# A change to a kernel

A Trainium2 kernel in Tile. Each change is traced through the code before it is run; then its result is given, and at the end why.

## The inputs

The reference program's inputs, by name, type and shape:

~~~text
x: float32 [4096, 512]
adj: int32 [4096, 4096]
L0_gnn_W: float32 [8, 512, 64]
L0_gnn_a: float32 [8, 128, 1]
L1_gnn_W1: float32 [8, 512, 64]
L1_gnn_a1: float32 [8, 128]
L1_gnn_Wo: float32 [512, 512]
L1_gnn_ao: float32 [1024]
L1_gnn_lin1_w: float32 [512, 1024]
L1_gnn_lin1_b: float32 [1024]
L1_gnn_lin2_w: float32 [1024, 512]
L1_gnn_lin2_b: float32 [512]
~~~

## The kernel

This version passes the check below. Parts that the changes do not touch are left out, as marked.

~~~python
import heapq
import math
from contextlib import ExitStack
import concourse.bass as bass
import concourse.tile as tile
from concourse import mybir
from concourse.bass import ts
from concourse.masks import make_identity
from concourse._compat import with_exitstack
F32 = mybir.dt.float32
BF16 = mybir.dt.bfloat16
I32 = mybir.dt.int32
# ... lines 13 to 17 left out
PSUM = bass.MemoryType.PSUM
DRAM = bass.MemoryType.DRAM
P = 128
N = 4096
F = 512
NT = N // P
NB = 512
NBLK = N // NB
NJ = NB // P
FC = F // P
# ... lines 28 to 35 left out
HS = 8
DM = 64
HN = P // 2
GC = 6
GB = 5
KW = 512
FAR = -1e30
WIDE = 21
HD = DM + 1
DB = 2
DW = 4
# ... lines 47 to 50 left out
RATE = 0.00195312 / (sum((i + 1) ** -0.5 for i in range(N)) / N) ** 2
# ... lines 52 to 62 left out
class Part:
    def __init__(self, t):
# ... lines 65 to 70 left out
        while j < self.top:
            lim = min(self.top, (j // 1024 + 1) * 1024)
            lam, k = 0.0, j
            while k < lim:
# ... lines 75 to 82 left out
        lam = sum(rate(top, j) for j in range(N))
        k = 8
        while tail(lam, k) > 2e-6:
            k += 8
        self.k = k
        lams = [
            sum(rate(n, j) for n in range(top + h * HN, top + (h + 1) * HN) for j in range(N))
# ... lines 90 to 92 left out
        self.n = room(sum(lams))
# ... lines 94 to 96 left out
        assert self.off > 0 and self.chunks[0] + self.chunks[1] >= self.n
    def units(self):
# ... lines 99 to 101 left out
        for _ in range(steps - 1):
            assert a + size <= self.off and b - size >= self.chunks[0]
            out.append(([(a, size), (b - size, size)], list(range(size)), list(range(size, 2 * size))))
            a, b = a + size, b - size
        assert b - a <= GC
# ... lines 107 to 137 left out
):
# ... lines 139 to 142 left out
    const = ctx.enter_context(tc.tile_pool(name="const", bufs=1))
    dram = ctx.enter_context(tc.tile_pool(name="dram", bufs=1, space=DRAM))
    ident = const.tile([P, P], F32, name="ident")
    make_identity(nc, ident)
    ones = const.tile([P, P], F32, name="ones")
    nc.gpsimd.memset(ones, 1.0)
# ... lines 149 to 162 left out
    def row_of(rows, h, lo, n):
        flat = rows.rearrange("a b -> (a b)")
        return flat[h * N + lo : h * N + lo + n].partition_broadcast(P)
    def load_projection(pool, st, w, a):
# ... lines 167 to 171 left out
        with tc.tile_pool(name=f"wload_{st.name}", bufs=2) as wp:
# ... lines 173 to 181 left out
    def project(sb, ps, st, proj, src, t):
        w_sb, wa = proj
        hs, dm = st.heads, st.dim
        xt = sb.tile([P, FC, P], F32, name="xt")
        pt = ps.tile([P, FC, P], F32, name="pt")
        for c in range(FC):
            nc.tensor.transpose(pt[:, c, :], src[:, ts(c, P)], ident)
        nc.scalar.copy(xt, pt)
        ph = ps.tile([P, hs, dm], F32, name="ph")
        for c in range(FC):
            nc.tensor.matmul(ph, xt[:, c, :], w_sb[:, c], start=(c == 0), stop=(c == FC - 1))
        pa = ps.tile([P, 2, hs], F32, name="pa")
        for c in range(FC):
            nc.tensor.matmul(pa, xt[:, c, :], wa[:, c], start=(c == 0), stop=(c == FC - 1))
# ... lines 196 to 198 left out
        nc.scalar.copy(h_sb[:, :, :dm], ph)
# ... lines 200 to 202 left out
    def to_rows(sb, ps, cols, rows, hs):
        flat = cols.rearrange("p h t -> p (h t)")
        total = hs * NT
        for lo in range(0, total, P):
            n = min(P, total - lo)
            pr = ps.tile([P, P], F32, name="pr")
            nc.tensor.transpose(pr[:n, :], flat[:, lo : lo + n], ident)
            rsb = sb.tile([P, P], F32, name="rsb")
            nc.vector.tensor_copy(rsb[:n, :], pr[:n, :])
            nc.sync.dma_start(rows[lo : lo + n, :], rsb[:n, :])
    def row_shifts(st, first):
        hs = st.heads
        with tc.tile_pool(name=f"mx_{st.name}", bufs=1) as big, tc.tile_pool(
            name=f"mx2_{st.name}", bufs=2
        ) as sb, tc.tile_pool(name=f"mxp_{st.name}", bufs=2, space=PSUM) as ps:
# ... lines 218 to 265 left out
    def column_sums(pool, ps, st, hsb):
# ... lines 267 to 269 left out
        for lo in range(0, w, step):
            pc = ps.tile([P, step], F32, name="pc")
            for c in range(NT):
                nc.tensor.matmul(
                    pc, ones, hsb[:, c, lo : lo + step], start=(c == 0), stop=(c == NT - 1)
# ... lines 275 to 278 left out
        tiles = []
# ... lines 280 to 336 left out
    def heads_attention(st, first, nxt, proj_of, finish):
        hs, dm, w = st.heads, st.dim, st.width
        with ExitStack() as pools:
            big = pools.enter_context(tc.tile_pool(name=f"big_{st.name}", bufs=1))
            proj = load_projection(big, nxt, *proj_of)
# ... lines 342 to 344 left out
            ps = pools.enter_context(tc.tile_pool(name=f"ps_{st.name}", bufs=1, space=PSUM))
            hsb = load_h(big, st)
            cs = column_sums(big, ps, st, hsb).rearrange("p (h w) -> p h w", h=hs)
            for b in range(NBLK):
                masks = load_mask(sb, sb, b, first)
                num = big.tile([P, NJ, hs, w], F32, name="num")
                for h in range(hs):
# ... lines 352 to 364 left out
                    for j in range(NJ):
                        nc.tensor.transpose(po[:, j, :w], ot[:, ts(j, P)], ident[:w, :w])
                    nc.scalar.copy(num[:, :, h, :], po[:, :, :w])
                o = big.tile([P, NJ, F], F32, name="o")
                for j in range(NJ):
# ... lines 370 to 373 left out
                    nc.gpsimd.tensor_mul(fix, cs, none[:, :, None].to_broadcast([P, hs, w]))
# ... lines 375 to 377 left out
                    nc.gpsimd.tensor_mul(
                        o[:, j, :].rearrange("p (h o) -> p h o", h=hs),
                        nj[:, :, :dm],
                        rd[:, :, None].to_broadcast([P, hs, dm]),
                    )
                finish(sb, o, b)
                for j in range(NJ):
                    project(sb, ps, nxt, proj, o[:, j, :], b * NJ + j)
    def finish0(sb, o, b):
        for j in range(NJ):
            xr = sb.tile([P, F], F32, name="xr")
            nc.sync.dma_start(xr, x[ts(b * NJ + j, P), :])
            nc.gpsimd.tensor_add(o[:, j, :], o[:, j, :], xr)
        tiles = [o[:, j, :] for j in range(NJ)]
# ... lines 392 to 397 left out
    with tc.tile_pool(name="pre1", bufs=1) as big, tc.tile_pool(name="pre", bufs=3) as sb, \
            tc.tile_pool(name="prep", bufs=2, space=PSUM) as ps:
        proj = load_projection(big, st0, w0, a0)
        for t in range(NT):
            xr = sb.tile([P, F], F32, name="xr")
            nc.sync.dma_start(xr, x[ts(t, P), :])
            project(sb, ps, st0, proj, xr, t)
# ... lines 405 to 410 left out
    with tc.tile_pool(name="big_l2", bufs=1) as big, tc.tile_pool(name="sb_l2", bufs=2) as sb, \
            tc.tile_pool(name="wk_l2", bufs=2) as wk, \
            tc.tile_pool(name="acc_l2", bufs=1, space=PSUM) as pacc, \
            tc.tile_pool(name="ps_l2", bufs=1, space=PSUM) as ps:
# ... lines 415 to 423 left out
        nc.tensor.transpose(pb, l1b_r, ident[:HC, :HC])
# ... lines 425 to 428 left out
        for c in range(FC):
            for k in range(NT):
                nc.tensor.matmul(
                    pcs[:, c : c + 1], hsb[:, k, ts(c, P)], ones[:, :1],
# ... lines 433 to 436 left out
        for b in range(NBLK):
# ... lines 438 to 452 left out
            for i in range(G):
                nc.tensor.matmul(den, ones, total[:, i, :], start=(i == 0), stop=(i == G - 1))
# ... lines 455 to 477 left out
                xr = sb.tile([P, F], F32, name="xr")
# ... lines 479 to 509 left out
):
    nc = tc.nc
    pts = parts()
    for n, p in enumerate(pts):
        p.first = sum(q.n for q in pts[:n])
        p.at = sum(q.blocks for q in pts[:n])
    total = sum(p.n for p in pts)
    blocks_ = sum(p.blocks for p in pts)
# ... lines 518 to 520 left out
    const = ctx.enter_context(tc.tile_pool(name="sconst", bufs=1))
    layers = ctx.enter_context(ExitStack())
    lists_ = layers.enter_context(tc.tile_pool(name="slists", bufs=1, side="right"))
    dram = ctx.enter_context(tc.tile_pool(name="sdram", bufs=1, space=DRAM))
    nc.scalar.preload_act_table_set("natural_log_exp_and_others")
    ident = const.tile([P, P], F32, name="s_ident")
    make_identity(nc, ident)
    ident_b = const.tile([P, P], BF16, name="s_identb")
    nc.vector.tensor_copy(ident_b, ident)
    half_b = const.tile([P, P], BF16, name="s_halfb")
    nc.vector.tensor_scalar(half_b, ident, 0.5, None, op0=OP.mult)
    ones_w = const.tile([P, P], F32, name="s_ones")
    nc.gpsimd.memset(ones_w, 1.0)
    ones = ones_w[:, 0:1]
# ... lines 535 to 552 left out
    class Stage2:
        def __init__(self, name, heads, dim, dest_first):
            self.name, self.heads, self.dim, self.dest_first = name, heads, dim, dest_first
            self.row = F + heads if heads > 1 else F + 2
            self.part = HF + heads // 2
            self.wide = HF + heads
            self.table = dram.tile([N + 1, self.row], F32, name=f"table_{name}")
# ... lines 560 to 563 left out
            self.xparts = lists_.tile([P, FC, NT], F32, name=f"xparts_{name}")
# ... lines 565 to 568 left out
    def by_head(a):
        n = a.shape[-1] // HD * HD
        if len(a.shape) == 2:
# ... lines 572 to 612 left out
    def turn_in(sb, ps, st, src, t):
        pt = ps.tile([P, FC, P], F32, name="pt", tag="ph")
        for c in range(FC):
            nc.tensor.transpose(pt[:, c, :], src[:, ts(c, P)], ident)
        xt = sb.tile([P, FC, P], F32, name="xt")
        for c in range(FC):
            nc.scalar.activation(
                xt[:, c, :], pt[:, c, :], AF.Copy, accum_out=st.xparts[:, c, t : t + 1]
            )
        return xt
    def project_half(ps, st, columns, j, n=P):
        ph = ps.tile([P, st.wide], F32, name="ph")
        for c in range(FC):
            nc.tensor.matmul(ph[:n], columns(c), st.w[:, c, j], start=(c == 0), stop=(c == FC - 1))
        return ph
    def project_in(ps, st, columns, n=P):
        return [project_half(ps, st, columns, j, n) for j in range(2)]
    def part_out(st, hrow, ph, j, t, n=P):
        hs = st.heads
        part = HF + hs // 2 if hs > 1 else HF + j
        at = j * st.part if hs > 1 else 1 + j * HF
        nc.scalar.copy(hrow[:n, at : at + part], ph[:n, :part])
        if t < NT:
            m = hs // 2 if hs > 1 else 1 - j
            if m:
                nc.scalar.copy(st.s[:, t, j * m : (j + 1) * m], ph[:, st.wide - m :])
    def project_out(sb, st, halves, t, n=P):
        hs = st.heads
        hrow = sb.tile([P, F + HS], F32, name="hrow")[:n, : st.row]
        if hs == 1:
            nc.scalar.copy(hrow[:, 0:1], ones[:n])
        for j, ph in enumerate(halves):
            part = HF + hs // 2 if hs > 1 else HF + j
            at = j * st.part if hs > 1 else 1 + j * HF
            nc.scalar.copy(hrow[:, at : at + part], ph[:n, :part])
        nc.sync.dma_start(st.table[t * P : t * P + n, :], hrow)
        st.hrow = hrow
        if t < NT:
            for j, ph in enumerate(halves):
                m = hs // 2 if hs > 1 else 1 - j
                if m:
                    nc.scalar.copy(st.s[:, t, j * m : (j + 1) * m], ph[:, st.wide - m :])
    def split_s(sb, st, lo, n):
        shape = [P, n, 2, st.heads]
        s2 = sb.tile([P, 8, 2, HS], F32, name="s2")[:, :n, :, : st.heads]
        nc.vector.tensor_tensor(
            s2,
            st.s[:, lo : lo + n, None, :].to_broadcast(shape),
            half[:, None, :, None].to_broadcast(shape),
# ... lines 662 to 668 left out
    def row_of_s(diag, ps, st):
        per = min(st.heads, 4)
        for lo in range(0, st.heads, per):
            for h in range(per):
                nc.scalar.activation(diag[:, lo + h], ident, AF.Copy, scale=st.s[:, 0, lo + h : lo + h + 1])
            pr = ps.tile([P, 4, P], F32, name="pr", tag="ph")[:, :per]
            nc.tensor.matmul(pr, ones_w, diag[:, lo : lo + per], start=True, stop=True)
            nc.scalar.copy(st.s_row[:, lo : lo + per], pr)
    def project_mean(sb, ps, st, xsum, mrow):
        pm = ps.tile([P, FC], F32, name="pm", tag="ph")
# ... lines 679 to 682 left out
        for j, ph in enumerate(project_in(ps, st, lambda c: mean[:, c : c + 1], 1)):
            nc.scalar.copy(mrow[:, j * st.part : (j + 1) * st.part], ph[:1, : st.part])
    def mean_of_all_but(pool, ps, st, t):
        rest = pool.tile([P, 2, FC], F32, name="rest_mean")
        for i, (lo, hi) in enumerate(((0, t), (t + 1, NT))):
            if lo < hi:
                nc.vector.tensor_reduce(rest[:, i], st.xparts[:, :, lo:hi], AX.X, OP.add)
# ... lines 690 to 694 left out
        mrow = pool.tile([1, F + HS], F32, name="mrow")[:, : st.row]
        if st.heads == 1:
            nc.scalar.copy(mrow[:, 0:1], ones[:1])
        for j, ph in enumerate(halves):
            part = HF + st.heads // 2 if st.heads > 1 else HF + j
            at = j * st.part if st.heads > 1 else 1 + j * HF
            nc.scalar.copy(mrow[:, at : at + part], ph[:1, :part])
        return mrow
    def finish_mean(ps, st, mrow):
        lo = 0 if st.heads > 1 else 1
        mid = st.row // 2
        for a, b in ((lo, mid), (mid, st.row)):
            pm = ps.tile([P, st.wide], F32, name="ph")
# ... lines 708 to 710 left out
    def edge_constants(big):
# ... lines 712 to 737 left out
        before = big.tile([P, P], F32, name="before")
# ... lines 739 to 743 left out
        after = big.tile([P, P], F32, name="after")
# ... lines 745 to 755 left out
        def by_parts(name, of, rows=slice(0, P), rest=None):
            out_ = big.tile([P, len(pts)], F32, name=name)
            if rest is not None:
                nc.gpsimd.memset(out_, rest)
            v = 0
            while v < len(pts):
                e = v
                while e < len(pts) and of(pts[e]) == of(pts[v]):
                    e += 1
                nc.gpsimd.memset(out_[rows, v:e], float(of(pts[v])))
# ... lines 766 to 771 left out
        rooms = {
            "n": by_parts("room_n", lambda p: 2 * p.chunks[0] * P),
            "all": by_parts("room", lambda p: p.n * P),
# ... lines 775 to 777 left out
    class Clock:
# ... lines 779 to 783 left out
        def tick(self, cost):
            end = self.now + cost
            self.spare = min(self.spare + 1.5 * cost, 4.0)
            while True:
                if self.due and self.due[0][0] <= end:
                    at, _, fn, args = heapq.heappop(self.due)
# ... lines 790 to 799 left out
    def find_edges(big, sb, ps, pk, constants, clock, between):
        frac, places, iota_e, iota_k, row1, own_b, before, values, mids, ends_at, rooms = constants
# ... lines 802 to 813 left out
        while heavy or light:
            turns_ += heavy[:1] + light[:2]
            heavy, light = heavy[1:], light[2:]
        assert sorted(turns_) == list(range(nv))
        tiles = []
# ... lines 819 to 841 left out
        def fill(i):
# ... lines 843 to 846 left out
            for j in [a] + list(range((a // KW + 1) * KW, b, KW)):
                e, w = min(b, (j // KW + 1) * KW), j // KW
                out_ = key[:, j - w0_ : e - w0_]
                ways = [(half_b, sgs[pts[v].t, 0]), (ident_b, sgs[pts[v].t, 1])]
                for i_, (of, sg) in enumerate(ways):
                    nc.tensor.matmul(out_, of, sg[:, j % HW : j % HW + e - j], start=(i_ == 0), stop=False)
                nc.tensor.matmul(out_, places[:, w], frac[:, j % KW : j % KW + e - j], start=False, stop=True)
            clock.spare -= 1.29 * (b - a) / 1024
        def front(v, lst):
# ... lines 856 to 862 left out
            nc.scalar.activation(signs, lst, AF.Sign, bias=values["under"], accum_out=balance[:, 0:1])
            nc.scalar.activation(
                signs[:, :more], lst[:, :more], AF.Sign, bias=values["under"], accum_out=balance[:, 1:2]
            )
            nc.scalar.activation(qs[:, :wide], lst, AF.Identity, bias=values[2048.0], scale=2048.0)
# ... lines 868 to 887 left out
        def middle(v, qs, lim, off):
# ... lines 889 to 896 left out
            nc.scalar.activation(middles[:, v : v + 1], prs, AF.Identity, bias=lim[:, 0:1], scale=-2.0)
            nc.scalar.activation(qs[:, k:], prs, AF.Identity, bias=off, scale=-1.0)
# ... lines 899 to 901 left out
            nc.scalar.activation(far, iota_e[:, :wide], AF.Square, bias=middles[:, v : v + 1], scale=2.0)
# ... lines 903 to 905 left out
            shape = [P, 2, k + 1]
            nc.gpsimd.tensor_mul(q2, qs[:, None, :].to_broadcast(shape), half[:, :, None].to_broadcast(shape))
# ... lines 908 to 918 left out
        waiting, using, side, comparing = [], [], [], []
# ... lines 920 to 924 left out
        def back(v, rhs, rest, lo, per):
# ... lines 926 to 929 left out
            nc.tensor.matmul(
                pl, ident_b, own_b[:, None, kmax - k :].to_broadcast([P, m, k + 2]), start=True, stop=False
            )
            last = None
            for block, groups, chunks in blocks_in(p, lo, m):
                for of, w in ((rhs, k + 2), (rest, k + 1)):
# ... lines 936 to 938 left out
                    last = pl[:, chunks, :w], s1[:, ts(p.at + block, P)], of[:, groups, :w]
# ... lines 940 to 943 left out
        def settle(lo, hi):
            if lo == hi:
                return
            assert found.issuperset(range(lo, hi))
# ... lines 948 to 952 left out
        def settle_all():
            lo = settled[0]
            while lo < settled[1] and lo in found:
                lo += 1
            hi = settled[1]
            while hi > lo and hi - 1 in found:
# ... lines 959 to 965 left out
        def picks(v, lo, per, pl):
# ... lines 967 to 972 left out
            shape, cost = [P, m, k], 0.07 + m * k / 960
            nc.vector.tensor_tensor(
                sel, iota_k[:, lo : lo + m, : MORE + p.k], pl[:, :, k : k + 1].to_broadcast(shape), op=OP.is_equal
# ... lines 976 to 987 left out
        def step():
            one = side.pop(0)
            cost = next(one, None)
            if cost is not None:
                side.append(one)
                clock.tick(cost)
        def maxima(v, cand):
            p, at = pts[v], 0
            while done[0] < len(windows) and windows[done[0]][0] == v:
                i = done[0]
                _, w0_, a, b = windows[i]
# ... lines 999 to 1008 left out
                while signed and signed[0][0] <= i + 2:
                    sign(*signed.pop(0)[1:])
        def rounds(n, v, cand):
            p = pts[v]
            k, more = p.k, p.more
            size = cand.shape[1]
            skip = sum(n_ <= 8 for _, n_ in p.segs)
# ... lines 1016 to 1035 left out
        for g, (v, _, a, _) in enumerate(windows):
# ... lines 1037 to 1041 left out
        for t, h in [stream.pop(0) for _ in range(2)]:
# ... lines 1043 to 1055 left out
        for _ in range(2):
            load(*stream.pop(0))
        between(-1)
        while signed[0][0] <= 3:
# ... lines 1060 to 1062 left out
        for n, v in enumerate(turns_):
# ... lines 1064 to 1066 left out
            while len(lists) > 2 or any(8 * len(pts[q].segs) > 128 for q in lists if size > 128):
# ... lines 1068 to 1075 left out
        while side or clock.due or clock.idle:
# ... lines 1077 to 1082 left out
        assert settled[0] == settled[1]
# ... lines 1084 to 1089 left out
        pt = ps.tile([P, nv], F32, name="pt_n", tag="small")
        nc.tensor.matmul(pt[:1], ones, counts, start=True, stop=True)
        full = big.tile([1, nv], F32, name="full")
        nc.vector.tensor_tensor(full, pt[:1], rooms["all"][:1], op=OP.is_gt)
# ... lines 1094 to 1131 left out
    def both_runs(a, u, base=0):
        (one, n), (two, m) = u.runs
        assert n == m and two > one
# ... lines 1135 to 1141 left out
    def units_of(order):
        units = []
        for t in order:
# ... lines 1145 to 1159 left out
    class Attention:
        def __init__(self, st, gp, wk, pacc, ps, sb=None):
            self.st, self.gp, self.wk, self.pacc, self.ps, self.sb = st, gp, wk, pacc, ps, sb
            self.s, self.ls, self.acc, self.seen = {}, {}, {}, {}
        def gather(self, u):
            u.g = self.gp()
            if u.t == 0:
                nc.gpsimd.dma_start(
                    u.g[:, : u.n, : self.st.row],
# ... lines 1169 to 1171 left out
            for k, c in enumerate(u.chunks):
                nc.gpsimd.indirect_dma_start(
                    out=u.g[:, k, : self.st.row],
# ... lines 1175 to 1180 left out
        def spread(self, t):
            st, hs = self.st, self.st.heads
            base, n = parts_of(t)[0].first, sum(p.n for p in parts_of(t))
            for name, of in (("s", self.s), ("ls", self.ls)):
                of[t] = self.sb.tile([P, WIDE, hs], F32, name=f"{name}{hs}", tag=name, bufs=3)[:, :n]
            def scores(p, lo):
                pss = self.ps.tile([P, 20, 3, hs], F32, name="pss")
                m = min(20, p.n - lo)
                nc.tensor.matmul(
                    pss[:, :m], ident_b,
                    hole[:, p.first + lo : p.first + lo + m, :, None].to_broadcast([P, m, 3, hs]),
# ... lines 1192 to 1202 left out
            def collect(lo, pss):
                nc.vector.tensor_reduce(
                    self.s[t][:, lo : lo + pss.shape[1]], pss.rearrange("p m a h -> p m h a"), AX.X, OP.add
# ... lines 1206 to 1242 left out
        def scores(self, u):
# ... lines 1244 to 1248 left out
            d = by_head(u.g[:, : u.n])[:, :, :, DM] if hs > 1 else u.g[:, : u.n, F + 1 : self.st.row]
# ... lines 1250 to 1274 left out
        def weights_of_first(self, u):
            d = u.g[:, : u.n, F + 1]
            low = self.sb.tile([P, GC], F32, name="low", bufs=2)[:, : u.n]
            nc.scalar.activation(low, d, AF.Exp, scale=0.2)
            u.w = self.sb.tile([P, GC, P], F32, name="w0", bufs=2)
            for k in range(u.n):
                nc.scalar.activation(u.w[:, k], self.st.s_row[:, 0], AF.Exp, scale=0.8, bias=d[:, k : k + 1])
# ... lines 1282 to 1293 left out
        def add(self, u):
            self.scale(u)
            self.sum(u)
        def scale(self, u):
# ... lines 1298 to 1300 left out
            if u.first:
                left = [sum(p.chunks[h] for p in pts if p.t == u.t) for h in range(2)]
# ... lines 1303 to 1308 left out
            if whole_:
                k = n // 2
                assert u.slots == [list(range(k)), list(range(k, n))]
                shape = [P, 2, k, HN]
                nc.vector.tensor_tensor(
                    sm[:, :n].rearrange("p (g k) w -> p g k w", g=2),
                    iota_n.rearrange("p (g w) -> p g w", g=2)[:, :, None, :].to_broadcast(shape),
                    both_runs(nl, u)[:, :, :, None].to_broadcast(shape),
                    op=OP.is_equal,
                )
            for g, slots in enumerate(u.slots):
                of_g = iota_n[:, g * HN : (g + 1) * HN]
                if hs > 1 and slots and not whole_:
                    k, n_ = slots[0], len(slots)
                    c = u.chunks[k]
                    assert u.chunks[k : k + n_] == list(range(c, c + n_))
                    shape = [P, n_, HN]
                    nc.vector.tensor_tensor(
                        sm[:, at : at + n_],
                        of_g[:, None, :].to_broadcast(shape),
                        nl[:, c : c + n_, None].to_broadcast(shape),
# ... lines 1330 to 1341 left out
            if hs > 1:
                body = u.g[:, :n].rearrange("p n (h w) -> p (n h) w", w=HD)[:, :, :DM]
                wp = u.wp[:, :n].rearrange("p n h -> p (n h)")
                nc.vector.tensor_mul(body, body, wp[:, :, None].to_broadcast(body.shape))
        def sum(self, u):
            if u.t == 0:
                return self.add_first(u)
            hs, n, todo, sm = self.st.heads, u.n, u.todo, u.sm
            if u.first:
                self.acc[u.t] = self.pacc.tile([P, 2, F], F32, name="acc")
            acc, part = self.acc[u.t], self.st.part
            if hs > 1:
                halves = u.g[:, :n].rearrange("p n (j w) -> p (n j) w", j=2)
                ways = [(acc[:, j, :part], lambda k, j=j: halves[:, 2 * k + j]) for j in range(2)]
            else:
                ways = [
                    (acc[:, 0, : HF + 1], lambda k: u.g[:, k, : HF + 1]),
                    (acc[:, 1, 1 : HF + 1], lambda k: u.g[:, k, HF + 1 : F + 1]),
                ]
            for m in sorted({x[0] for x in todo}):
                for out_, rows in ways:
                    for i, g, k, slot, start, stop in todo:
                        if i == m:
                            nc.tensor.matmul(
                                out_[g * HN : (g + 1) * HN], sm[:, slot], rows(k), start=start, stop=stop
                            )
# ... lines 1368 to 1375 left out
        def normal(self, sb, t, o=None):
            if o is None:
                o = sb.tile([P, F], F32, name="o")
            acc, rd = self.acc.pop(t), self.st.rd[:, t]
            if self.st.heads > 1:
                shape = [P, 2, HS // 2, DM]
                nc.vector.tensor_tensor(
                    o.rearrange("p (j h w) -> p j h w", j=2, w=DM),
                    by_head(acc[:, :, : self.st.part])[:, :, :, :DM],
                    rd.rearrange("p (j h) -> p j h", j=2)[:, :, :, None].to_broadcast(shape),
# ... lines 1386 to 1392 left out
    class First:
        def __init__(self, at, sb, pacc, turns):
            self.at, self.st, self.sb, self.pacc, self.turns = at, at.st, sb, pacc, turns
            self.total = sb.tile([P, 2, at.st.part], F32, name="total0", bufs=1)
            self.rows, self.w, self.asked, self.made, self.sorted, self.summed = {}, {}, 0, 0, 0, 0
            self.step, self.since = -DW, {}
            self.acc = None
        def ask(self):
            while self.asked < min(self.summed + DW, NT):
                rows = self.rows[self.asked] = self.sb.tile([P, F + HS], F32, name="rows0", bufs=DW)
                nc.sync.dma_start(rows, self.st.table[ts(self.turns[self.asked], P), :])
                self.since[self.asked] = self.step
                self.asked += 1
        def make(self, step=0):
            b = self.made
            self.step = step
            if b == min(self.summed + DW, NT) or step - self.since[b] < REST:
                return
            self.made += 1
            rows = by_head(self.rows[b])
            d = rows[:, :, DM]
            d8 = self.sb.tile([P, HS], F32, name="d8", bufs=2)
            w = self.w[b] = self.sb.tile([P, HS, P], F32, name="w0", bufs=DW)
            nc.scalar.activation(d8, d, AF.Copy, scale=0.8)
            nc.scalar.activation(d, d, AF.Exp, scale=0.2)
            for h in range(HS):
                nc.scalar.activation(w[:, h], self.st.s_row[:, h], AF.Exp, scale=0.8, bias=d8[:, h : h + 1])
            for h in range(HS):
                nc.scalar.activation(rows[:, h, :DM], rows[:, h, :DM], AF.Copy, scale=rows[:, h, DM : DM + 1])
        def sort_out(self):
            b = self.sorted
            if b == self.made:
                return
            self.sorted += 1
            w = self.w[b]
            nc.vector.scalar_tensor_tensor(
                w, w, 1.0, mask0[:, self.turns[b], None, :].to_broadcast([P, HS, P]), op0=OP.max, op1=OP.mult
            )
        def add(self, n):
            acc = self.acc = self.pacc.tile([P, 2, F], F32, name="acc")
            lo, hi = self.summed, min(self.summed + n, self.sorted)
            self.summed = hi
            for b in range(lo, hi):
                rows, w = self.rows.pop(b), self.w.pop(b)
                for j in range(2):
                    for k in range(HS // 2):
                        h = j * HS // 2 + k
                        nc.tensor.matmul(
                            acc[:, j, k * HD : (k + 1) * HD], w[:, h], rows[:, h * HD : (h + 1) * HD],
                            start=(b == lo and k == 0), stop=(b == hi - 1 and k == HS // 2 - 1),
                        )
            self.begun = lo == 0
            self.ask()
        def take(self):
            if self.acc is None:
                return
            part = self.acc[:, :, : self.st.part]
            if self.begun:
                nc.vector.tensor_copy(self.total, part)
            else:
                nc.vector.tensor_add(self.total, self.total, part)
            self.acc = None
            if self.summed == NT:
                self.at.acc[0] = self.total
    def elu(sb, o):
        ex = sb.tile([P, F], F32, name="ex")
        nc.scalar.activation(ex, o, AF.Relu, scale=-1.0)
        nc.scalar.activation(ex, ex, AF.Exp, scale=-1.0)
        return lambda: nc.vector.scalar_tensor_tensor(o, ex, -1.0, o, op0=OP.add, op1=OP.max)
    def layernorm(sb, y):
        bs = sb.tile([P, 6], F32, name="bs")
        nc.vector.bn_stats(bs, y)
        mv = sb.tile([P, 2], F32, name="mv")
        nc.vector.bn_aggr(mv, bs)
        rs = sb.tile([P, 2], F32, name="rstd")
        lg, r = rs[:, 0:1], rs[:, 1:2]
        nc.scalar.activation(lg, mv[:, 1:2], AF.Ln, bias=eps)
        nc.scalar.activation(r, lg, AF.Exp, scale=-0.5)
        def rest():
            nc.vector.scalar_tensor_tensor(lg, mv[:, 1:2], EPS, r, op0=OP.add, op1=OP.mult)
            nc.vector.scalar_tensor_tensor(lg, lg, -0.5, r, op0=OP.mult, op1=OP.mult)
            nc.vector.scalar_tensor_tensor(r, lg, 1.5, r, op0=OP.add, op1=OP.mult)
            nc.vector.tensor_scalar(y, y, mv[:, 0:1], r, op0=OP.subtract, op1=OP.mult)
        return rest
    def heads_layer(gp, wk, sb, pp, st, nxt, fetch, finish, clear):
        many = [t for i in range(8) for t in (2 + i, NT // 2 - i)][: NT // 2 - 1]
        order = [t for pair in zip(range(NT - 1, NT // 2, -1), many) for t in pair] + [1]
        assert sorted(order) == list(range(1, NT))
        units = units_of(order)
        units[-1:] = units[-1].cut(units[-1].n - 2)
        units[:1] = units[0].cut(2)
        groups = [(1, 1), (2, 6), (8, 8), (16, 8), (24, 8)]
        with tc.tile_pool(name=f"ha_{st.name}", bufs=2, space=PSUM, reuse_waits="tile") as pacc, \
                tc.tile_pool(name=f"hp_{st.name}", bufs=1, space=PSUM, reuse_waits="tile") as one, \
                tc.tile_pool(name=f"hq_{st.name}", bufs=2, space=PSUM, reuse_waits="tile") as ps, \
                tc.manual_schedule():
# ... lines 1489 to 1496 stand in the diff
                at.gather(u)
            for t in order[:2]:
                extra[t] = fetch(t)
            for _ in range(DW):
                first.make()
                first.sort_out()
            first.add(DW)
            first.take()
            for t in order[:2]:
                at.spread(t)()
            at.weights(units[0])
            def divide_first():
                at.inverse(sb, 0)
                o = at.normal(sb, 0, spare())
                finish(o, 0, extra.pop(0))()
                return norm, 0, o, lambda: None
            def spare():
                return first.sb.tile([P, F + HS], F32, name="rows0", bufs=DW)[:, :F]
            def divide(t):
                at.inverse(sb, t)
                o = at.normal(sb, t)
# ... lines 1518 to 1524 stand in the diff
            def rows(t, halves):
                project_out(pp, nxt, halves, t)
                out_.add(t)
                if t == 0:
                    return row, 0
                lo, n = next((lo, n) for lo, n in groups if lo <= t < lo + n)
                return (split, lo, n) if out_.issuperset(range(lo, lo + n)) else None
            def row(t):
                row_of_s(first.sb.tile([P, HS, P], F32, name="w0", bufs=DW), ps, nxt)
            def split(lo, n):
                split_s(pp, nxt, lo, n)
            def run(of):
                mine = [way for way in ways if way[0] is of]
                for way in ([w for w in mine if w[1] != 0] or mine)[:1]:
                    ways.remove(way)
# ... lines 1540 to 1545 stand in the diff
                spread = None
# ... lines 1547 to 1563 stand in the diff
                        resting = i + 2
# ... lines 1565 to 1579 stand in the diff
                    ways.append(divide_first())
                if spread:
                    spread()
# ... lines 1583 to 1594 stand in the diff
    late = layers.enter_context(tc.tile_pool(name="late", bufs=1, side="right"))
    st0.s_row = st1.s_row = late.tile([P, HS, P], F32, name="s_row")
    with ExitStack() as pools:
        big = pools.enter_context(tc.tile_pool(name="eb", bufs=1))
        sb = pools.enter_context(tc.tile_pool(name="es", bufs=2))
        ps = pools.enter_context(tc.tile_pool(name="ep", bufs=1, space=PSUM))
        pp = pools.enter_context(tc.tile_pool(name="eq", bufs=2, space=PSUM))
        pk = pools.enter_context(tc.tile_pool(name="ek", bufs=2, space=PSUM))
        constants = edge_constants(big)
        clock = Clock()
        xsum = big.tile([P, F], F32, name="xsum")
        def weigh(steps, gap, lag):
            for i, make in enumerate(steps):
                clock.later(i * gap, lambda make=make: clock.later(lag, make()))
        xrs = {}
        def ask0(t):
            if t < NT:
                xrs[t] = sb.tile([P, F], F32, name="xr")
                nc.sync.dma_start(xrs[t], x[ts(t, P), :])
        def turn0(t):
            xr = xrs.pop(t)
            pt = pp.tile([P, FC, P], F32, name="pt", tag="ph")
            for c in range(FC):
                nc.tensor.transpose(pt[:, c, :], xr[:, ts(c, P)], ident)
            xt = sb.tile([P, FC, P], F32, name="xt")
            nc.scalar.copy(xt, pt)
            if t == 0:
                nc.gpsimd.tensor_copy(xsum, xr)
            elif t < NT - 1:
                nc.gpsimd.tensor_add(xsum, xsum, xr)
            if t == NT - 2:
                clock.idle.append((clock.now + 2.0, 2.3, mean_of_most, ()))
            ask0(t + 2)
            clock.idle.append((clock.now + 2.0, 1.95, half0, (t, xt, 0)))
        def mean_of_most():
            clock.mrow = sb.tile([1, F + HS], F32, name="mrow", bufs=1)[:, : st0.row]
            project_mean(sb, pp, st0, xsum, clock.mrow)
        def half0(t, xt, j):
            ph = project_half(pp, st0, lambda c: xt[:, c, :], j)
            clock.later(1.5, out0, t, ph, j)
            if j == 0:
                clock.idle.append((clock.now + 0.5, 1.95, half0, (t, xt, 1)))
        def out0(t, ph, j):
            if j == 0:
                clock.hrow = sb.tile([P, F + HS], F32, name="hrow")
            part_out(st0, clock.hrow, ph, j, t)
            if j == 0:
                return
            nc.sync.dma_start(st0.table[ts(t, P), :], clock.hrow)
            if t % 8 == 7:
                clock.later(0.5, split_s, sb, st0, t - 7, 8)
            if t == 0:
                clock.later(1.0, row_of_s, sb.tile([P, HS, P], F32, name="diag", bufs=1), pp, st0)
            if t == NT - 1:
                st0.hrow = clock.hrow
                clock.later(0.5, lambda: finish_mean(pp, st0, clock.mrow))
            else:
                clock.idle.append((clock.now, 0.95, turn0, (t + 1,)))
        def mask_of_0(c):
            raw = sb.tile([P, 8, P], I32, name="raw0", bufs=1)
            nc.sync.dma_start(raw, adj_t[c * 8 * P : (c + 1) * 8 * P, 0:P].rearrange("(c p) n -> p c n", p=P))
            clock.later(4.0, lambda: nc.vector.tensor_scalar(mask0[:, ts(c, 8)], raw, 0.5, None, op0=OP.is_gt))
        def between(n):
            if n in (6, 9, 12, 15):
                mask_of_0((n - 6) // 3)
            if n < 0:
                clock.later(5.0, weigh, load_projection(big, sb, st0, w0, a0), 1.4, 2.8)
                clock.later(12.0, ask0, 0)
                clock.later(12.0, ask0, 1)
                clock.idle.append((clock.now + 18.0, 0.95, turn0, (0,)))
            if n == 14:
                steps = load_projection(late, sb, st1, w1, a1)
                clock.later(20.0, weigh, steps, 4.0, 3.0)
            if n == 22:
                steps = load_projection(late, sb, st2, wo, ao)
                clock.later(20.0, weigh, steps, 4.0, 3.0)
        find_edges(big, sb, ps, pk, constants, clock, between)
    keep = ctx.enter_context(tc.tile_pool(name="lk", bufs=GT, reuse_waits="tile"))
    wk = ctx.enter_context(tc.tile_pool(name="lw", bufs=3, reuse_waits="tile"))
    sb = ctx.enter_context(tc.tile_pool(name="ls", bufs=2, reuse_waits="tile"))
    pp = layers.enter_context(tc.tile_pool(name="lp", bufs=2, side="right", reuse_waits="tile"))
    more = layers.enter_context(tc.tile_pool(name="lg", bufs=GB - GT, side="right", reuse_waits="tile"))
    whole = layers.enter_context(tc.tile_pool(name="lf", bufs=1, side="right", reuse_waits="tile"))
    turns = [0]
    def gp():
        turns[0] += 1
        return (keep if (turns[0] - 1) % GB < GT else more).tile([P, GC, F + HS], F32, name="g")
    def fetch0(t, xr=None):
        if xr is None:
            xr = sb.tile([P, F], F32, name="xr", bufs=3)
        nc.sync.dma_start(xr, x[ts(t, P), :])
        return xr
    def finish0(o, t, xr):
        nc.vector.tensor_add(o, o, xr)
        norm = layernorm(sb, o)
        def rest():
            norm()
            nc.sync.dma_start(x1_d[ts(t, P), :], o)
        return rest
    heads_layer(gp, wk, sb, pp, st0, st1, fetch0, finish0, True)
    heads_layer(gp, wk, sb, pp, st1, st2, lambda t, xr=None: None, lambda o, t, _: elu(sb, o), False)
    with tc.tile_pool(name="ta", bufs=2, space=PSUM, reuse_waits="tile") as pacc, \
            tc.tile_pool(name="tp", bufs=1, space=PSUM, reuse_waits="tile") as ps, tc.manual_schedule():
# ... lines 1698 to 1701 left out
        assert sorted(sum(blocks, [])) == list(range(NT))
        order = [t for block in blocks for t in block]
        units = units_of(order)
        units[:1] = units[0].cut(2)
        at = Attention(st2, lambda: keep.tile([P, GC, F + HS], F32, name="g"), wk, pacc, ps)
# ... lines 1707 to 1723 left out
        def turn(t, o):
            b = next(b for b, block in enumerate(blocks) if t in block)
            j, nb = blocks[b].index(t), len(blocks[b])
            if j == 0:
                while any(r[0] in firsts and r[1] == b - 2 for r in ready):
                    piece()
                hts[b] = big.tile([P, FC, NB], F32, name="sht", bufs=2)
            pt = ps.tile([P, FC, P], F32, name="pt")
            for c in range(FC):
                nc.tensor.transpose(pt[:, c, :], o[:, ts(c, P)], ident)
            nc.scalar.copy(hts[b][:, :, ts(j, P)], pt)
# ... lines 1735 to 1750 left out
        def piece():
            close()
            of, *what = ready.pop(0)
            of(*what)
        def close():
            while open_:
# ... lines 1757 to 1763 left out
        def left_sums(a11, a12, a21, a22, names, shape):
            s1_, s2_, s4_ = (big.tile(shape, F32, name=name) for name in names)
# ... lines 1766 to 1771 left out
        def right_sums(b11, b12, b21, b22, names, shape):
            t1_, t2_, t4_ = (big.tile(shape, F32, name=name) for name in names)
# ... lines 1774 to 1787 left out
        def quarters(a, b):
            wide = len(blocks[b]) * HN
            half_ = a.shape[1] // 2
# ... lines 1791 to 1825 left out
        def first1(b, ks, own):
            if ks[0] == 0:
                hids[b] = big.tile([P, HC, NB], F32, name="shid")
                shape = [P, 2, NB // 2]
# ... lines 1830 to 1853 left out
        def first3(b, ks, own):
# ... lines 1855 to 1857 left out
            def rest():
                _, c12, c21, c22 = own["hid"]
# ... lines 1860 to 1909 left out
        def second3(b, r, own):
# ... lines 1911 to 1913 left out
            def rest():
                xr = own[1].rearrange("p (j f) -> p j f", j=2)
                plus(own[0][:, HF:], own[0][:, HF:], y_[:, :HF])
                plus(xr, xr, x_[:, None, :HF].to_broadcast([P, 2, HF]))
# ... lines 1918 to 1932 left out
        for last, block in zip(blocks, blocks[1:]):
            chunks = sum(size_of(u) for u in units if u.t in block)
            pace.update((t, 4 * len(last) / chunks) for t in block)
        due, folded = 0.0, None
        for i, u in enumerate(units):
            if i == 2:
                pb = ps.tile([P, HC], F32, name="pt")
                nc.tensor.transpose(pb, l1b_r, ident[:HC, :HC])
                nc.vector.tensor_copy(l1b, pb)
            pos = order.index(u.t)
# ... lines 1943 to 1953 left out
            if u.first and pos > 0:
                at.inverse(sb, order[pos - 1])
# ... lines 1956 to 1959 left out
            if u.first and pos > 0:
                folded = order[pos - 1], fold(order[pos - 1])
            due = min(due + size_of(u) * pace[u.t], 5.0)
            while due >= 1 and ready:
# ... lines 1964 to 1967 left out
        at.inverse(sb, order[-1])
        turn(order[-1], fold(order[-1]))
# ... lines 1970 to 1972 left out
        pf = ps.tile([P, FC, P], F32, name="pt")
        nc.tensor.matmul(pf[:1, 0, 0:1], worst[:, 0:1], ones, start=True, stop=True)
        nc.vector.tensor_copy(flag, pf[:1, 0, 0:1])
        while ready:
# ... lines 1977 to 1986 left out
):
# ... lines 1988 to 1991 left out
    full = nc.values_load(flag[0:1, 0:1], min_val=0, max_val=P, skip_runtime_bounds_check_because="a sum of 128 zeros and ones")
    with tc.If(full > 0):
        dense_path(tc, x, adj, adj_t, *rest)
def kernel(**inputs):
# ... lines 1996 to 2016 left out
    for name, a in host.items():
        a = np.ascontiguousarray(a)
        arrays[f"in_{name}_dram"] = a
        args.append(
            nc.dram_tensor(f"in_{name}_dram", a.shape, mybir.dt.from_np(a.dtype), kind="ExternalInput").ap()
        )
    args.append(nc.dram_tensor("out_0_dram", (N, F), F32, kind="ExternalOutput").ap())
# ... lines 2024 to 2027 left out
~~~

## The check

Each version is built for the chip and then run in the instruction-level simulator with its race detector on. The run must end, and the outputs must be finite and agree with the reference within bounds. A version can fail by a data race, a semaphore race, a deadlock, NaN or inf, wrong values, a read of memory that it has not written, or a refusal by the build. The simulator fills memory that was never written with NaN and refuses most reads of bytes that still belong to an earlier tile. Tile gives a tile its slot at its first write; tiles of one tag take their slots in the order in which the code first writes them, while other ready work may be reordered; a deadlock over slots is found when the kernel is built.

## Change 1, to the kernel above

~~~diff
--- before.py
+++ after.py
@@ -1489,8 +1489,12 @@
             at = Attention(st, gp, wk, pacc, one, whole)
             extra = {}
             if clear:
-                for _ in range(GB):
-                    nc.vector.memset(gp().rearrange("p k f -> p (k f)").bitcast(BF16), 0.0)
+                for i in range(GB):
+                    g = gp().rearrange("p k f -> p (k f)")
+                    if i % 3:
+                        nc.vector.memset(g, 0.0)
+                    else:
+                        nc.scalar.activation(g, ones.to_broadcast(g.shape), AF.Copy, scale=0.0)
             first = First(at, whole, pacc, order[:-1] + [0, 1])
             first.ask()
             for u in units[:GB]:
@@ -1518,7 +1522,16 @@
                 return norm, t, o, finish(o, t, extra.pop(t))
             def norm(t, o, rest):
                 rest()
-                xt = turn_in(pp, ps, nxt, o, t)
+                pt = ps.tile([P, FC, P], F32, name="pt", tag="ph")
+                for c in range(FC):
+                    nc.tensor.transpose(pt[:, c, :], o[:, ts(c, P)], ident)
+                return turned, t, pt
+            def turned(t, pt):
+                xt = pp.tile([P, FC, P], F32, name="xt")
+                for c in range(FC):
+                    nc.scalar.activation(
+                        xt[:, c, :], pt[:, c, :], AF.Copy, accum_out=nxt.xparts[:, c, t : t + 1]
+                    )
                 return project, t, xt
             def project(t, xt):
                 return rows, t, project_in(ps, nxt, lambda c: xt[:, c, :])
@@ -1540,6 +1553,12 @@
                     nxt_ = of(*way[1:])
                     if nxt_:
                         ways.append(nxt_)
+                    return True
+                return False
+            def make_room():
+                while sum(way[0] is norm for way in ways) > 1:
+                    run(norm)
+                    run(turned)
             ways, out_, resting = [], set(), None
             for i, u in enumerate(units):
                 pos = order.index(u.t)
@@ -1547,17 +1566,21 @@
                 if u.first and pos + 2 < NT - 1:
                     spread = at.spread(order[pos + 2])
                     extra[order[pos + 2]] = fetch(order[pos + 2])
-                run(project)
                 if i + 1 < len(units):
                     at.weights(units[i + 1])
                 taken = u.first and first.sorted - first.summed >= min(DB, NT - first.summed) > 0
                 if i > 0:
                     first.make(i)
+                late_split = [way for way in ways if way[0] is split]
+                run(turned)
+                run(rows)
+                run(row)
                 held = None
                 at.scale(u)
                 first.take()
                 if taken:
                     first.add(DB)
+                    make_room()
                     held = divide(order[pos - 1]) if pos > 0 else None
                     if first.summed == NT:
                         extra[0] = fetch(0, spare())
@@ -1565,15 +1588,14 @@
                 at.sum(u)
                 if i + GB < len(units):
                     at.gather(units[i + GB])
-                late_split = [way for way in ways if way[0] is split]
-                run(rows)
-                run(row)
                 if first.sorted < first.made - 1 or first.made == NT:
                     first.sort_out()
-                run(norm)
+                if not run(project):
+                    run(norm)
                 if held:
                     ways.append(held)
                 elif u.first and pos > 0:
+                    make_room()
                     ways.append((divide, order[pos - 1]))
                     run(divide)
                 if i == resting:
@@ -1583,12 +1605,15 @@
                 if late_split:
                     run(split)
             assert resting and resting < len(units) - 4
-            assert all(way[0] is split for way in ways)
+            make_room()
             ways.append((divide, order[-1]))
             run(divide)
+            while any(way[1] != order[-1] for way in ways if way[0] in (norm, turned)):
+                for of in (project, rows, row, split, norm, turned):
+                    run(of)
             mrow = mean_of_all_but(pp, ps, nxt, order[-1])
             while ways:
-                for of in (project, rows, row, split, norm, divide):
+                for of in (project, rows, row, split, norm, turned, divide):
                     run(of)
                     if of is rows and len(out_) == NT:
                         finish_mean(ps, nxt, mrow)
~~~

### Trace

1. Hunks in order.
 - (a) Clearing of the GB = 5 gather tiles "g": i = 0, 3 become a ScalarE Copy of `ones` with scale 0.0; i = 1, 2, 4 a VectorE fp32 memset.
 - (b) `norm` is split into `norm` (transposes into `pt`, tag "ph", pool hq) and `turned` (ScalarE reads of `pt`, writes `xt` and `xparts`).
 - (c) `run` returns a flag; `make_room` is new.
 - (d) In the loop, `turned`, `rows`, `row` move ahead of `at.scale`; `make_room()` precedes the held divide.
 - (e) `if not run(project): run(norm)` replaces two unconditional runs; `make_room()` also comes before the other divide.
 - (f) At the end the assert goes, and a drain loop precedes `mean_of_all_but`.

2. Does the clear leave zeros everywhere? `g` is [128, 6·520] = [128, 3120] fp32. `ones` is `ones_w[:, 0:1]`, set to 1.0 by the GpSimd memset, and [P, 1] broadcasts to [128, 3120]. The ScalarE page gives out = func(scale·in + bias), so 1·0 = 0. SBUF input and output are legal for ScalarE. i % 3 covers each i from 0 to 4. `gp()` still takes five turns. This closes: same bytes, same value.

3. Is the late-split order kept? `late_split` is still computed before `run(rows)`, so a split that this trip's `rows` produces does not itself trigger `run(split)` on this trip. Harmless.

4. Who holds the "ph" slots? Pool hq has `bufs=2`. `project_half` takes `name="ph"`, `pt` and `pr` use `tag="ph"`: two slots in all.
 - A pending `turned` holds one (`pt`, unread).
 - A pending `rows` holds two (both halves of `project_in`, read only in `project_out`).
 - A pending `norm`, `project` or `split` holds none.
 Before the change, `turn_in` wrote and read `pt` in one call, and the loop ran `rows` before `norm`. Now any transpose written while `rows` is pending, or any `project` while `turned` is pending, needs a third slot.

5. Plain trip: `run(turned)` frees `pt`; `run(rows)` frees both halves; `row` takes slots and reads them at once. Then `project` or `norm`, never both. So 2 or 1 slots are held at the trip's end. The first pair of hunks is sound for such a trip.

6. Held branch: `make_room()` comes after `turned` and `rows`, with no slot held. `run(norm)` takes one slot and `run(turned)` returns it. This call is closed by the earlier `run(rows)`.

7. Other branch: `make_room()` comes after `if not run(project): run(norm)`. If `project` ran, `rows` is pending with both slots. If then more than one `norm` waits, `run(norm)` writes `pt` as a third "ph". Can both hold? That needs two waiting norms and a waiting project on a trip with `u.first` and no `taken`.

8. Rate of work. Outside `make_room`, each tile now takes up two trips, one for `norm` and one for `project`; formerly one trip could run both a `project` and a `norm`, of different tiles. Trips per tile follow from chunks over GC = 6. RATE gives an average degree of 8; a tile t has about 33150/sqrt(128(t + 0.5)) edges. Tile 31: about 520 edges, 5 chunks with margin, one unit. Tile 22: about 620, 6 chunks, one unit. Tile 16: about 720, 7 chunks, two units. Tile 1: about 2390, near 21 chunks, which agrees with WIDE = 21. The exact `room` and `units` lines are left out, so these are estimates. The order pairs 31, 2, 30, 16, 29, 3, 28, 15, and so on: for most of the order, single-unit tiles alternate with tiles of two or three.

9. Run by hand, pattern light L (1 unit), heavy H1, H2, boundaries not taken, starting empty.
 - L: divide, norms 1. H1: norm runs, divide, norms 1. H2: turned, project, norms 1.
 - L: rows, norm, divide, norms 1. H1: turned, project, divide, norms 2. H2: rows, norm, norms 1, turned pending.
 - L: turned, project, norms 1, divide, norms 2. H1: rows, norm, norms 1, divide, norms 2. H2: turned, project, norms 2.
 - L: rows, norm, divide, norms 2. H1: turned, project (rows pending, 2 slots), `make_room` sees 2 and calls `run(norm)`.
 Backlog grows because three trips serve four demands. Held boundaries empty it safely, but only 14 such boundaries exist: 4 blocks are summed first, then (32 − 4)/2. There are 30 boundaries. After `divide_first`, norm of tile 0 stands in the count too, served last by `run`, so two norms are reached sooner.

10. Is that third slot really a cycle? The PE transposes in `norm` wait for the release of a half that `rows` reads. `rows` is run only on the next trip. Meanwhile `make_room` calls `run(turned)`, whose ScalarE reads wait for those transposes and stand ahead of the ScalarE copies of `rows`. Under `tc.manual_schedule()` the traced order appears to be the issue order, and the Trainium skill's PSUM page states that ScalarE's queue is strict FIFO. PE waits for ScalarE, ScalarE for PE: no exit.

11. End of the layer. Suppose the last trip ends with `project`: `rows` holds two slots. The drain loop tests only `norm` and `turned` ways, so it is skipped, and `mean_of_all_but` obtains `halves` (the call is left out, most likely `project_in`) with both slots taken. Suppose instead it ends with `norm` of t: `turned` t is pending. The loop runs `norm` 1 then `turned` t, exits with `turned` 1 holding a slot, and the same call finds one slot free. If t is 0, `run` prefers `turned` 1, then `project` 1 needs two slots while `turned` 0 holds one. The removed assert had guaranteed an empty list here. With tile 0 served last, the final tile's four or five units give norm, project, norm 0, project 0, which may leave `rows` pending.

12. Other tags. `o` with two slots: `make_room` leaves at most one waiting norm before a divide. `divide_first` has no `make_room`, yet its `layernorm` takes `mv` and `rstd` from `sb` with bufs=2; two norms already waiting would make a third. A second possible slot cycle of the same kind.

13. Weighing. The clear, the accumulations and operand legality hold. The weak point is the two-slot "ph" tag against the new pending `pt`, with `make_room` run behind a pending `rows`, and the final mean. The exact units are left out, so the trip is estimated rather than certain, but several routes lead to the same slot cycle. The forecast is a deadlock over slots found at build.

Verdict before the run: it deadlocks (chance of passing: 34 in 100).

### Result

The version deadlocked.

~~~text
DeadlockException: Deadlock detected!
Tile xr_5870 (needed by I-5871, InstDMACopy from kernel.py::1710) is waiting for a slot of tag 'xr' (without tag= or offset=, a tile's tag is its name) of pool 'ls' (bufs=3); all of that tag's slots are held by xr_5505, xr_5605, xr_5753.
Tile o_5919 (needed by I-5920, InstTensorTensor from kernel.py::1382) is waiting for a slot of tag 'o' (without tag= or offset=, a tile's tag is its name) of pool 'ls' (bufs=2); all of that tag's slots are held by o_5659, o_5813.
Tile g_5974 (needed by I-5977, InstDMACopy from kernel.py::1173) is waiting for a slot of tag 'g' (without tag= or offset=, a tile's tag is its name) of pool 'lk' (bufs=4); all of that tag's slots are held by g_5569, g_5632, g_5836, g_5898.
If the tiles on a line above must be live at the same time, raise bufs= for their tag or give some of them another tag.
  line 2049, in kernel: with tile.TileContext(nc) as tc:
~~~

## Trying a fix

The message names three waits: `xr_5870` for one of three "xr" slots, `o_5919` (`normal`, line 1382) for one of two "o" slots, `g_5974` for one of four "g" slots. No line names "ph". On a held trip, `fetch(order[pos + 2])` queues the load of `xr_5870` on SP. `run(norm)` then runs a waiting `norm`, whose `x1_d` store queues behind that load. `o_5919` needs the store to release an older `o`; `xr_5870` needs `finish0` of that same divide to release an `xr`. Neither can move; the gather is likely held behind them. A repair must put the load after the divide, which serves both branches. The "ph" and "mv"/"rstd" routes of steps 10 to 12 need mending too, as does `st.hrow`, which must likely end as the last tile's.

~~~diff
--- before.py
+++ after.py
@@ -1558,6 +1558,6 @@
             def make_room():
                 while sum(way[0] is norm for way in ways) > 1:
-                    run(norm)
-                    run(turned)
+                    for stage in (rows, turned, project, rows, norm, turned):
+                        run(stage)
             ways, out_, resting = [], set(), None
             for i, u in enumerate(units):
@@ -1566,5 +1566,4 @@
                 if u.first and pos + 2 < NT - 1:
                     spread = at.spread(order[pos + 2])
-                    extra[order[pos + 2]] = fetch(order[pos + 2])
                 if i + 1 < len(units):
                     at.weights(units[i + 1])
@@ -1600,16 +1599,17 @@
                     run(divide)
                 if i == resting:
+                    make_room()
                     ways.append(divide_first())
                 if spread:
+                    extra[order[pos + 2]] = fetch(order[pos + 2])
                     spread()
                 if late_split:
                     run(split)
             assert resting and resting < len(units) - 4
-            make_room()
+            while ways:
+                for of in (turned, project, rows, row, split, norm):
+                    run(of)
             ways.append((divide, order[-1]))
             run(divide)
-            while any(way[1] != order[-1] for way in ways if way[0] in (norm, turned)):
-                for of in (project, rows, row, split, norm, turned):
-                    run(of)
             mrow = mean_of_all_but(pp, ps, nxt, order[-1])
             while ways:
~~~

Stores of `norm` no longer stand behind a load that waits for the coming divide, and three `xr` slots cover the three tiles then live. `make_room` empties `rows` and `turned` before each transpose, so "ph" needs two slots and "xt" at most two. Before `divide_first` one norm waits at most. The final tile starts with an empty list, as the removed assert demanded. The risk is another queue-order cycle through left-out lines; the counts make a pass more likely. Chance of passing: 77 in 100.

The patched version passed the check.

The run shows that the hunks together end the deadlock; the moved load was not tried alone, but by the printed order it is the hunk that takes the load out of the cycle. The patched version was not run on a chip. It cures the fault, giving up the earlier residual load. No run tested the "ph", `divide_first` and end hunks alone; `st.hrow` was a guess at left-out lines. "On a held trip": `g_5898` was gathered between 5870 and 5919, so the unheld branch. "must" is too strong: a fourth "xr" slot would also break this cycle, if memory has room for it. "empty list": the assert allowed `split`.

## Why change 1 failed

Where `tc.manual_schedule()` fixes the order in which a DMA queue issues, a store must not stand behind a load whose own slot can come free only after that store. Here the load of `xr_5870` waits for the coming divide, that divide waits for an `o`, and the change lets the store that frees this `o` be issued after the load. That `tc.manual_schedule()` keeps the code's order is inferred from its name and the message; the slot rule is in the check's text. In the passing kernel `run(norm)` ran on every trip, so at most one waiting norm held an `o`, and the reused `o` had its store issued before the fetch.

On a chip. The build stops while the instructions are being ordered, so no program exists and nothing reaches a chip.

The trace in hindsight. The outcome was foreseen by a wrong cause: steps 7, 10 and 11 blame tag "ph", which the message does not name.

Step 12 came nearest. Its count, "`make_room` leaves at most one waiting norm before a divide", is right, but it leaves out the norm just run, which still owns its `o` until its store is done. Step 9's "Held boundaries empty it safely" is false for the same reason: there too the fetch stands before `make_room()`. `xr` was never counted.

Step 9's "three trips serve four demands" is false for the first pair. By step 8's formula tile 2 has about 1,850 edges, at least 15 chunks, at least three units; `units[:1] = units[0].cut(2)` also splits the unit of tile 31, so tiles 31 and 2 give at least five trips. Tile 3, with about 1,570 edges and at least 13 chunks, also needs three units, so tiles 29 and 3 give at least four.

Step 11's "had guaranteed an empty list here" is false: the assert also let `split` entries wait.

Steps 8, 9 and 11 rest on left-out lines. No run tested the "ph" routes or the doubt about `divide_first` alone. The patched version closes them as well: `make_room` drains `rows` and `turned` first and also runs before `divide_first()`, and the list is emptied before the last divide.

To carry over. When stores are moved or delayed in a manually scheduled loop, list for each bounded tag who holds its slots at every load on the same DMA queue, and check that no store needed to free the load's slot stands behind that load.
